# A change to a kernel

A Trainium2 kernel in raw Bass. Each change is traced through the code before it is run; then its result is given, and at the end why.

## The inputs

The reference program's inputs, by name, type and shape:

~~~text
dense_ctx: float32 [512, 16]
ids: int32 [512, 32]
tbl_0: float32 [1250, 32]
tbl_1: float32 [12500, 32]
tbl_2: float32 [1250, 32]
tbl_3: float32 [1000, 32]
tbl_4: float32 [125000, 32]
tbl_5: float32 [1000, 32]
tbl_6: float32 [12500, 32]
tbl_7: float32 [1250, 32]
tbl_8: float32 [12500, 32]
tbl_9: float32 [12500, 32]
tbl_10: float32 [1000, 32]
tbl_11: float32 [1250, 32]
tbl_12: float32 [125000, 32]
tbl_13: float32 [12500, 32]
tbl_14: float32 [125000, 32]
tbl_15: float32 [1000, 32]
tbl_16: float32 [125000, 32]
tbl_17: float32 [1250, 32]
tbl_18: float32 [12500, 32]
tbl_19: float32 [125000, 32]
tbl_20: float32 [125000, 32]
tbl_21: float32 [12500, 32]
tbl_22: float32 [1000, 32]
tbl_23: float32 [1250, 32]
tbl_24: float32 [125000, 32]
tbl_25: float32 [1250, 32]
tbl_26: float32 [1250, 32]
tbl_27: float32 [1250, 32]
tbl_28: float32 [1250, 32]
tbl_29: float32 [1000, 32]
tbl_30: float32 [1000, 32]
tbl_31: float32 [1000, 32]
W_top1: float32 [272, 512]
b_top1: float32 [512]
W_top2: float32 [512, 256]
b_top2: float32 [256]
W_top3: float32 [256, 1]
L0_rec_filter_0: float32 [1, 1024, 128]
L0_rec_filter_1: float32 [1, 4096, 128]
~~~

## The kernel

This version passes the check below. Lines that stand in the diff are not repeated here, as marked.

~~~python
from contextlib import ExitStack
import concourse.bass as bass
from concourse import mybir
ALU = mybir.AluOpType
ACT = mybir.ActivationFunctionType
F32 = mybir.dt.float32
F32R = mybir.dt.float32r
I32 = mybir.dt.int32
P = 128
N_IN_FLIGHT = 4
def cin_tower(nc, dense_ctx, ids, tables, W_top1, b_top1, W_top2, b_top2, W_top3,
              filter_0, filter_1, eye, fold_scale, out):
    B, D_CTX = dense_ctx.shape
    F = ids.shape[1]
    D = tables[0].shape[1]
    N = filter_0.shape[2]
    H1 = W_top1.shape[1]
    H2 = W_top2.shape[1]
    BT = B // P
    DC = 4
    C = DC * P
    CPB = D // DC
    CHUNKS = BT * CPB
    ROWS = F + 16
    KT = 4
    J = N // 32
    G = F // 4
    GS = G // 2
# ... lines 29 to 34 stand in the diff
    xt = nc.dram_tensor("xt_scratch", (CHUNKS, ROWS, C), F32).ap()
    w0_mm = nc.dram_tensor("w0_second_index_twice", (F, 2 * F, N), F32).ap()
    w0_hh = nc.dram_tensor("w0_first_index_twice", (2 * F, F, N), F32).ap()
    CH = ROWS * C
    with ExitStack() as ctx:
        def sb(name, shape, dt=F32):
            return ctx.enter_context(nc.sbuf_tensor(name, shape, dt))
        def psum(name, shape):
            return ctx.enter_context(nc.psum_tensor(name, shape, F32))
        def sem(name):
            return ctx.enter_context(nc.semaphore(name))
# ... lines 46 to 52 stand in the diff
        idx = sb("idx", [P, F], I32)
        emb = sb("emb", [P, F * D])
        emb_sorted = sb("emb_sorted", [P, CPB, F * DC])
        xt_stage = sb("xt_stage", [P, CPB, P])
        xa = sb("xa", [P, 2, G, C])
        xb = sb("xb", [P, KT, C])
        xm = sb("xm", [P, C])
        x16 = sb("x16", [3 * F, 2, C])
        prev = sb("prev", [P, 2, C])
        prev_rep = sb("prev_rep", [P, 2, J, C])
        relu1 = sb("relu1", [P, 2, C])
        hi = sb("hi", [P, R, 2, C], F32R)
        lo = sb("lo", [P, R, 2, C], F32R)
        whole = sb("whole", [P, R, 2, C])
        small = sb("small", [3 * F, C])
        small_split = sb("small_split", [3 * F, C], F32R)
        w1_raw = sb("w1_raw", [P, J, GS, N])
        w1_hi = sb("w1_hi", [P, J, GS, N], F32R)
        w1_lo = sb("w1_lo", [P, J, GS, N], F32R)
        w1_whole = sb("w1_whole", [P, J, G - GS, N])
        w0_a = sb("w0_a", [P, KT, N])
        w0_b = sb("w0_b", [P, KT, N])
        w0_hi = sb("w0_hi", [P, KT, N], F32R)
        w0_lo = sb("w0_lo", [P, KT, N], F32R)
        w16 = sb("w16", [3 * F, N])
        w16_split = sb("w16_split", [3 * F, N], F32R)
        sum0 = sb("sum0", [P, C])
        sum1 = sb("sum1", [P, C])
        half_sum = sb("half_sum", [P, 2, 2 * P])
        pooled0 = sb("pooled0", [P, BT, P])
        pooled1 = sb("pooled1", [P, BT + 1, P])
        ctx_in = sb("ctx_in", [P, BT, D_CTX])
        ctx_t = sb("ctx_t", [D_CTX, B])
        wt1_sb = sb("wt1_sb", [P, 2, H1])
        wt1_ctx = sb("wt1_ctx", [D_CTX, H1])
        wt2_sb = sb("wt2_sb", [P, H1 // P, H2])
        wt3_sb = sb("wt3_sb", [P, H2 // P])
        bt1_sb = sb("bt1_sb", [P, H1 // P])
        bt2_sb = sb("bt2_sb", [P, H2 // P])
# ... lines 92 to 97 stand in the diff
        w0_loaded = sem("w0_loaded")
        w1_loaded = sem("w1_loaded")
        tower_loaded = sem("tower_loaded")
# ... lines 101 to 112 stand in the diff
        product_ready = sem("product_ready")
        hi_ready = sem("hi_ready")
        lo_ready = sem("lo_ready")
        split_used = sem("split_used")
        small_ready = sem("small_ready")
        small_hi_ready = sem("small_hi_ready")
        small_lo_ready = sem("small_lo_ready")
        whole_ready = sem("whole_ready")
        whole_free = sem("whole_free")
        l0_done = sem("l0_done")
        l0_evacuated = sem("l0_evacuated")
        l1_cleared = sem("l1_cleared")
        l1_evacuated = sem("l1_evacuated")
        summed0 = sem("summed0")
        summed1 = sem("summed1")
        folded0 = sem("folded0")
        folded1 = sem("folded1")
        ctx_turned = sem("ctx_turned")
        ctx_ready = sem("ctx_ready")
        tower_mm = sem("tower_mm")
        tower_relu = sem("tower_relu")
        y_ready = sem("y_ready")
        y_written = sem("y_written")
# ... lines 136 to 148 stand in the diff
        def dram(tensor, offset, dims):
            return bass.AP(tensor.tensor, offset, dims)
        block = ctx.enter_context(nc.Block())
        @block.sync
        def _(sp):
            sp.dma_start(idx[:], ids[0:P, :]).then_inc(ids_loaded, 16)
            sp.dma_start(identity[:], eye).then_inc(consts_loaded, 16)
            sp.dma_start(halves[:], fold_scale).then_inc(consts_loaded, 16)
            sp.dma_start(ctx_in[:], dense_ctx.rearrange("(t p) f -> p t f", p=P)).then_inc(consts_loaded, 16)
            for j in range(J):
                for g in range(G):
                    dst = w1_raw[:, j, g, :] if g < GS else w1_whole[:, j, g - GS, :]
                    src = dram(filter_1, (g * N + 32 * j) * N, [[N, 32], [G * N * N, 4], [1, N]])
                    sp.dma_start(dst, src).then_inc(w1_loaded, 16)
            def work_out(x):
                return sp.snap(sp.to_reg(x))
# ... lines 165 to 185 stand in the diff
            def replicate_prev(q):
                for j in range(J):
# ... lines 188 to 203 stand in the diff
                    c_plus_2, prev_copies = value(c + 2), value(J * c + 1)
                    wholes, wholes_after = value(L1_PAIRS * c + 1), value(L1_PAIRS * (c + 1))
                    products_after = value(split_base(c) + L1_PAIRS)
                    if not last:
                        sp.wait_ge(small_ready, c_plus_2)
                        load_l0(next_but_one)
                    if not (last and par):
                        sp.wait_ge(l0_evacuated, c_plus_2)
                        sp.wait_ge(prev_in_psum, prev_copies)
                        sp.wait_ge(whole_ready, wholes)
                        replicate_prev(1 - par)
                    if not last:
# ... lines 216 to 235 stand in the diff
            def fold(which, total, summed, count, folded, before, dst):
                pool.wait_ge(summed, count)
                pool.tensor_tensor(half_sum[:, which, :], total[:, 0:2 * P], total[:, 2 * P:C],
                                   ALU.add).then_inc(folded, 1)
# ... lines 240 to 245 stand in the diff
                for k in range(L1_PAIRS):
                    j, g = k // (GS // 2), GS + 2 * (k % (GS // 2))
                    if k == 0:
                        pool.wait_ge(xa_loaded[par], 16 * (bt * (CPB // 2) + dg // 2 + 1))
                        pool.wait_ge(prev_replicated[par], 16 * J * (bt * (CPB // 2) + dg // 2 + 1))
                    pool.wait_ge(whole_free, L1_PAIRS * c + k + 1)
# ... lines 252 to 259 stand in the diff
                            pool.wait_ge(folded1, 2 * bt + 2)
                            pool.tensor_tensor(sum1[:], relu1[:, 0, :], relu1[:, 1, :], ALU.add).then_inc(summed1, 2)
                        else:
                            pool.wait_ge(summed1, c + 2)
                            pool.tensor_tensor(sum1[:], sum1[:], relu1[:, par, :], ALU.add).then_inc(summed1, 1)
                        if dg == 0:
                            fold(1, sum1, summed1, c + 3, folded1, 2 * bt, pooled1[:, bt, :])
                    if k == 5 and dg != CPB - 1:
                        pool.wait_ge(l0_evacuated, c + 2)
                        if dg == 0:
                            pool.wait_ge(folded0, 2 * bt + 1)
                            pool.tensor_tensor(sum0[:], prev[:, 0, :], prev[:, 1, :], ALU.add).then_inc(summed0, 2)
                        else:
                            pool.wait_ge(summed0, c + 2)
# ... lines 274 to 290 stand in the diff
                act.dma_start(dram(w0_mm, r * F * N, [[2 * F * N, F], [1, F * N]]),
                              dram(filter_0, 0, [[F * N, F], [1, F * N]])).then_inc(w0_doubled, 16)
                act.dma_start(dram(w0_hh, r * F * F * N, [[F * N, F], [1, F * N]]),
                              dram(filter_0, 0, [[F * N, F], [1, F * N]])).then_inc(w0_doubled, 16)
            act.wait_ge(w0_doubled, 64)
            act.dma_start(w0_a[:], dram(w0_mm, 0, [[(2 * F + 1) * N, F], [KT * N, 4], [1, KT * N]])).then_inc(
                w0_loaded, 16)
            for t in range(KT):
                act.dma_start(w0_b[:, t, :], dram(w0_hh, t * F * N, [[(F + 1) * N, F], [KT * F * N, 4], [1, N]])
                              ).then_inc(w0_loaded, 16)
            for r in range(3):
                act.dma_start(w16[F * r:F * (r + 1)], dram(w0_mm, 16 * N, [[(2 * F + 1) * N, F], [1, N]])).then_inc(
                    w0_loaded, 16)
            act.dma_start(wt1_sb[:], W_top1[0:2 * P, :].rearrange("(t p) n -> p t n", p=P)).then_inc(tower_loaded, 16)
            act.dma_start(wt1_ctx[:], W_top1[2 * N:2 * N + D_CTX, :]).then_inc(tower_loaded, 16)
            act.dma_start(wt2_sb[:], W_top2.rearrange("(t p) n -> p t n", p=P)).then_inc(tower_loaded, 16)
            with nc.allow_non_contiguous_dma(reason="a few hundred words, once"):
                act.dma_start(wt3_sb[:], W_top3.rearrange("(t p) n -> p (t n)", p=P)).then_inc(tower_loaded, 16)
                act.dma_start(bt1_sb[:], b_top1.rearrange("(t p) -> p t", p=P)).then_inc(tower_loaded, 16)
                act.dma_start(bt2_sb[:], b_top2.rearrange("(t p) -> p t", p=P)).then_inc(tower_loaded, 16)
            act.wait_ge(w0_loaded, 16 * (KT + 4))
            act.activation(w16_split[:], w16[:], ACT.Copy).then_inc(w_hi_ready, 1)
            act.wait_ge(w0_folded, 2)
            act.activation(w0_hi[:], w0_a[:], ACT.Copy).then_inc(w_hi_ready, 1)
            act.wait_ge(w1_loaded, 16 * J * G)
# ... lines 316 to 334 stand in the diff
            def small_high(c):
                act.wait_ge(small_ready, c + 1)
                act.activation(small_split[:], small[:], ACT.Copy).then_inc(small_hi_ready, 1)
# ... lines 338 to 356 stand in the diff
                    if k % 2 == 0:
                        j = k // 2 + 1
                        if j < J:
                            act.wait_ge(product_ready, base + k if k else base - L0_PAIRS)
                            act.activation(prev_ps[:, j % 2, :], prev_rep[:, par, j, :], ACT.Copy).then_inc(
                                prev_in_psum, 1)
                        elif not (last and par):
                            act.wait_ge(product_ready, base + k)
                            act.wait_ge(prev_replicated[1 - par], 16 * J * (it + 1 + par))
                            act.activation(prev_ps[:, 0, :], prev_rep[:, 1 - par, 0, :], ACT.Copy).then_inc(
                                prev_in_psum, 1)
                    act.wait_ge(split_used, base + k - R + 1)
                    split_high(base + k, b0 + k)
                    if k == 1:
                        act.wait_ge(l1_cleared, 1)
                        act.wait_ge(whole_free, L1_PAIRS * c + R)
                        act.wait_ge(summed1, c + 1)
                        act.activation(relu1[:, par, :], acc1[:], ACT.Relu).then_inc(l1_evacuated, 1)
# ... lines 375 to 390 stand in the diff
            act.wait_ge(summed1, CHUNKS + 1)
            act.activation(relu1[:, 0, :], acc1[:], ACT.Relu).then_inc(l1_evacuated, 1)
            act.wait_ge(tower_loaded, 16 * 6)
            for q in range(H1 // P):
# ... lines 395 to 402 stand in the diff
            act.activation(y, acc0[0:1, :], ACT.Copy).then_inc(y_ready, 1)
        @block.vector
        def _(dve):
            dve.memset(acc1[:], 0.0).then_inc(l1_cleared, 1)
            dve.wait_ge(consts_loaded, 48)
            dve.wait_ge(w0_loaded, 16 * (4 + KT))
            dve.tensor_tensor(w0_a[:], w0_a[:], w0_b[:], ALU.add).then_inc(w0_folded, 1)
            dve.wait_ge(w0_folded, 1)
            dve.tensor_scalar(w0_a[:, 0, :], w0_a[:, 0, :], halves[:, 0:1], None, ALU.mult).then_inc(w0_folded, 1)
            dve.wait_ge(w0_folded, 2)
            dve.wait_ge(w_hi_ready, 2)
            dve.tensor_tensor(w0_lo[:], w0_a[:], w0_hi[:].bitcast(F32), ALU.subtract).then_inc(w_lo_ready, 1)
            low_third = w16_split[2 * F:3 * F]
            dve.tensor_tensor(low_third, w16[2 * F:3 * F], low_third.bitcast(F32), ALU.subtract).then_inc(w_lo_ready, 1)
            dve.wait_ge(w_hi_ready, 3)
            dve.tensor_tensor(w1_lo[:], w1_raw[:], w1_hi[:].bitcast(F32), ALU.subtract).then_inc(w_lo_ready, 1)
            def low(n, slot):
# ... lines 420 to 447 stand in the diff
                pairs = L1_PAIRS if last else PAIRS
                dve.wait_ge(xa_loaded[par], 16 * (it + 1))
                for k in range(pairs):
                    dve.wait_ge(lo_ready, base + k - 1)
                    if k < L1_PAIRS:
                        j, g = k // 2, 2 * (k % 2)
                        if k % 2 == 0:
                            dve.wait_ge(prev_in_psum, J * c + j + 1)
                        dve.tensor_tensor(prod[:, (b0 + k) % 2], xa[:, par, g:g + 2, :],
                                          prev_ps[:, j % 2, None, :].to_broadcast([P, 2, C]),
# ... lines 458 to 464 stand in the diff
                        low(base + k - 1, b0 + k - 1)
                if not last:
                    dve.wait_ge(small_lo_ready, c + 2)
                    small_product()
                dve.wait_ge(split_used, base + pairs - R)
                low(base + pairs - 1, b0 + pairs - 1)
                if not last:
                    small_low(c + 2)
            with dve.Fori(0, CHUNKS // 2 - 1) as it:
                for par in range(2):
# ... lines 475 to 480 stand in the diff
            pe.wait_ge(consts_loaded, 48)
            for t in range(BT):
# ... lines 483 to 496 stand in the diff
                return pe.matmul(acc, w_lo, v_hi, start=False, stop=stop)
            def layer0(c, n, slot):
                for t in range(KT):
                    if t % 2 == 0:
                        pe.wait_ge(lo_ready, n + t // 2 + 1)
                    s = (slot + t // 2) % R
                    mm = three_passes(acc0[:], w0_hi[:, t, :], w0_lo[:, t, :], hi[:, s, t % 2, :],
                                      lo[:, s, t % 2, :], t == 0, False)
                    if t % 2 == 1:
# ... lines 506 to 517 stand in the diff
                for k in range(L1_PAIRS):
                    j, g = k // 2, 2 * (k % 2)
                    s = (b0 + k) % R
                    pe.wait_ge(lo_ready, base + k + 1)
                    for u in range(2):
                        mm = three_passes(acc1[:], w1_hi[:, j, g + u, :], w1_lo[:, j, g + u, :],
                                          hi[:, s, u, :], lo[:, s, u, :], k == 0 and u == 0, False)
                    mm.then_inc(split_used, 1)
                    pe.wait_ge(whole_ready, L1_PAIRS * c + k + 1)
                    for u in range(2):
# ... lines 528 to 559 stand in the diff
            mm.then_inc(tower_mm, 1)
def kernel(**inputs):
    import numpy as np
    import concourse.bacc as bacc
    from concourse.bass_utils import run_bass_kernel_spmd
    nc = bacc.Bacc("TRN2", target_bir_lowering=False, num_devices=1)
    arrays = {}
    def given(name, a):
        arrays[f"in_{name}"] = np.ascontiguousarray(a)
        a = arrays[f"in_{name}"]
        return nc.dram_tensor(f"in_{name}", a.shape, mybir.dt.from_np(a.dtype), kind="ExternalInput").ap()
    n_fields = inputs["ids"].shape[1]
    scale = np.ones((P, 1), np.float32)
    scale[::4] = 0.5
    args = [given("dense_ctx", inputs["dense_ctx"]), given("ids", inputs["ids"]),
            [given(f"tbl_{f}", inputs[f"tbl_{f}"]) for f in range(n_fields)]]
    args += [given(n, inputs[n]) for n in ("W_top1", "b_top1", "W_top2", "b_top2", "W_top3",
                                           "L0_rec_filter_0", "L0_rec_filter_1")]
    args += [given("eye", np.eye(P, dtype=np.float32)), given("fold_scale", scale)]
    y = nc.dram_tensor("y", (inputs["ids"].shape[0], 1), F32, kind="ExternalOutput").ap()
    cin_tower(nc, *args, y)
    r = run_bass_kernel_spmd(nc, [arrays], core_ids=[0])
    return r.results[0]["y"]
~~~

## The check

Each version is built for the chip and then run in the instruction-level simulator with its race detector on. The run must end, and the outputs must be finite and agree with the reference within bounds. A version can fail by a data race, a semaphore race, a deadlock, NaN or inf, wrong values, a read of memory that it has not written, or a refusal by the build. The simulator fills memory that was never written with NaN and refuses most reads of bytes that still belong to an earlier tile. The race detector takes semaphore waits and drains, with what follows from them, as order. Queue order serves between TensorE's matmuls and transposes, except in the row-tile case below; on another engine it does not order a compute instruction's write after an earlier compute instruction's read, whatever the distance. It also counts as data races, when nothing orders them, two engines on one PSUM bank and 32-partition quadrant, reads included; two matmuls from different row tiles of one tiling mode into one bank and quadrant; and two Pool instructions in which different Q7 cores both read or both write the same 16 partitions, the cores being counted from each operand's start partition. A wait on an engine's compute instruction covers its earlier compute instructions. Most reads of SBUF or PSUM bytes last written under another tensor's name are refused, padding included.

## Change 1, to the kernel above

~~~diff
--- before.py
+++ after.py
@@ -29,6 +29,7 @@
     L1_PAIRS = J * GS // 2
     L0_PAIRS = KT // 2
     PAIRS = L1_PAIRS + L0_PAIRS
+    EARLY = 3 * F // 4
     R = N_IN_FLIGHT
     assert (F, D, N, B % P) == (32, 32, 128, 0)
     assert (2 * PAIRS) % R == 0 and (2 * L0_PAIRS) % R == 0 and L1_PAIRS % R == 0
@@ -46,7 +47,6 @@
         acc0 = psum("acc0", [P, C])
         acc1 = psum("acc1", [P, C])
         prev_ps = psum("prev_ps", [P, 2, C])
-        turn_ps = prev_ps[:, 1, :]
         prod = psum("prod", [P, 2, 2, C])
         identity = sb("identity", [P, P])
         halves = sb("halves", [P, 1])
@@ -92,6 +92,9 @@
         h1 = xa[:, 0, 0:H1 // P, :]
         h2 = xa[:, 1, 0:H2 // P, :]
         y = small[0:1, :]
+        first_xb = prev_rep[:, 1]
+        first_xm = relu1[:, 1, :]
+        first_x16 = whole[0:3 * F, R - 1]
         ids_loaded = sem("ids_loaded")
         consts_loaded = sem("consts_loaded")
         w0_doubled = sem("w0_doubled")
@@ -101,12 +104,14 @@
         w0_folded = sem("w0_folded")
         w_hi_ready = sem("w_hi_ready")
         w_lo_ready = sem("w_lo_ready")
+        gathered_first = sem("gathered_first")
         gathered = sem("gathered")
         sorted_d = sem("sorted_d")
         transposed = sem("transposed")
         xt_staged = sem("xt_staged")
         xt_written = sem("xt_written")
         l0_loaded = sem("l0_loaded")
+        l0_chunk_1_loaded = sem("l0_chunk_1_loaded")
         xa_loaded = [sem(f"xa_loaded_{q}") for q in range(2)]
         prev_replicated = [sem(f"prev_replicated_{q}") for q in range(2)]
         prev_in_psum = sem("prev_in_psum")
@@ -136,13 +141,13 @@
         def split_base(c):
             return 2 * L0_PAIRS + PAIRS * c
         LAST_BASE = split_base(CHUNKS - 2) + L1_PAIRS
-        def loop_chunks(eng, body, prep, begin=None):
+        def loop_chunks(eng, body, begin=None):
             with eng.Fori(0, BT - 1) as bt:
                 if begin:
                     begin(bt + 1)
-                with eng.Fori(0, CPB // 2 - 1) as pair:
+                with eng.Fori(0, CPB // 2 - 2) as pair:
                     body(bt * (CPB // 2) + pair)
-                prep(bt + 1)
+                body(bt * (CPB // 2) + (CPB // 2 - 2), bt + 1)
                 body(bt * (CPB // 2) + (CPB // 2 - 1))
             with eng.Fori((BT - 1) * (CPB // 2), CHUNKS // 2 - 1) as half:
                 body(half)
@@ -165,21 +170,17 @@
             def load_ids(bt):
                 at = bt * (P * F) if isinstance(bt, int) else work_out(bt * (P * F))
                 sp.dma_start(idx[:], dram(ids, at, [[F, P], [1, F]])).then_inc(ids_loaded, 16)
-            def write_xt(bt):
-                value = int if isinstance(bt, int) else work_out
-                first = bt * (CPB * CH)
-                staged, written = value(2 * bt + 2), value(32 * bt + 32)
-                sp.wait_ge(xt_staged, staged)
-                sp.dma_start(dram(xt, first, [[P, P], [CH, CPB], [1, P]]), xt_stage[:]).then_inc(xt_written, 16)
-                sp.dma_start(dram(xt, first + F * C, [[P, 64], [CH, CPB], [1, P]]),
-                             xt_stage[0:64]).then_inc(xt_written, 16)
-                sp.wait_ge(xt_written, written)
-            def load_l0(at):
-                sp.dma_start(xb[:], dram(xt, at, [[C, F], [KT * C, 4], [1, KT * C]])).then_inc(l0_loaded, 16)
-                sp.dma_start(xm[:], dram(xt, at, [[C, F], [0, 4], [1, C]])).then_inc(l0_loaded, 16)
-                for r in range(3):
-                    sp.dma_start(x16[F * r:F * (r + 1)], dram(xt, at, [[C, F], [16 * C, 2], [1, C]])
-                                 ).then_inc(l0_loaded, 16)
+            def write_xt(first, half):
+                at = first + half * (CPB // 2 * CH)
+                part = xt_stage[:, CPB // 2 * half:CPB // 2 * (half + 1), :]
+                sp.dma_start(dram(xt, at, [[P, P], [CH, CPB // 2], [1, P]]), part).then_inc(xt_written, 16)
+                sp.dma_start(dram(xt, at + F * C, [[P, 64], [CH, CPB // 2], [1, P]]), part[0:64]).then_inc(xt_written, 16)
+            def load_l0(at, x_b=xb[:], x_m=xm[:], x_16=x16[:], done=l0_loaded):
+                sp.dma_start(x_b, dram(xt, at, [[C, F], [KT * C, 4], [1, KT * C]])).then_inc(done, 16)
+                sp.dma_start(x_m, dram(xt, at, [[C, F], [0, 4], [1, C]])).then_inc(done, 16)
+                for s in range(2):
+                    sp.dma_start(x_16[:, s, :], dram(xt, at + 16 * C * s, [[0, 3], [C, F], [1, C]])).then_inc(
+                        done, 16)
             def load_xa(at, q):
                 sp.dma_start(xa[:, q], dram(xt, at, [[0, 32], [G * C, 4], [1, G * C]])).then_inc(
                     xa_loaded[q], 16)
@@ -188,16 +189,22 @@
                     part = prev[32 * j:32 * (j + 1), q, :]
                     src = bass.AP(part.tensor, part.offset, [list(part.ap[0]), [0, 4], [1, C]])
                     sp.dma_start(prev_rep[:, q, j, :], src).then_inc(prev_replicated[q], 16)
-            write_xt(0)
+            sp.wait_ge(xt_staged, 1)
+            write_xt(0, 0)
+            sp.wait_ge(xt_written, 32)
             load_l0(0)
+            load_l0(CH, first_xb, first_xm, first_x16, l0_chunk_1_loaded)
             load_xa(0, 0)
-            sp.wait_ge(small_ready, 1)
-            load_l0(CH)
+            sp.wait_ge(xt_staged, 2)
+            write_xt(0, 1)
             load_xa(CH, 1)
             sp.wait_ge(l0_evacuated, 1)
             replicate_prev(0)
-            def two_chunks(it, last=False):
+            def two_chunks(it, next_bt=None, last=False):
                 value = int if last else work_out
+                if next_bt is not None:
+                    first = next_bt * (CPB * CH)
+                    staged, written = value(2 * next_bt + 2), value(64 * next_bt + 64)
                 for par in range(2):
                     c = 2 * it + par
                     next_but_one = (c + 2) * CH
@@ -216,20 +223,26 @@
                         sp.wait_ge(product_ready, products_after)
                         sp.wait_ge(whole_ready, wholes_after)
                         load_xa(next_but_one, par)
-            loop_chunks(sp, two_chunks, write_xt, load_ids)
+                if next_bt is not None:
+                    sp.wait_ge(xt_staged, staged)
+                    write_xt(first, 0)
+                    write_xt(first, 1)
+                    sp.wait_ge(xt_written, written)
+            loop_chunks(sp, two_chunks, load_ids)
             two_chunks(CHUNKS // 2 - 1, last=True)
             sp.wait_ge(y_ready, 1)
             sp.dma_start(out.rearrange("b o -> o b"), y).then_inc(y_written, 16)
             sp.wait_ge(y_written, 16)
         @block.gpsimd
         def _(pool):
-            def gather(fields):
+            def gather(fields, done=gathered):
                 for f in fields:
                     pool.indirect_dma_start(
                         emb[:, D * f:D * (f + 1)], None, tables[f],
-                        bass.IndirectOffsetOnAxis(ap=idx[:, f:f + 1], axis=0)).then_inc(gathered, 16)
+                        bass.IndirectOffsetOnAxis(ap=idx[:, f:f + 1], axis=0)).then_inc(done, 16)
             pool.wait_ge(ids_loaded, 16)
-            gather(range(F))
+            gather(range(EARLY), gathered_first)
+            gather(range(EARLY, F))
             pool.memset(sum0[:], 0.0).then_inc(summed0, 1)
             pool.memset(half_sum[:, 0, :], 0.0).then_inc(folded0, 1)
             pool.memset(sum1[:], 0.0).then_inc(summed1, 2)
@@ -240,6 +253,7 @@
                 pool.wait_ge(folded, before + 1)
                 pool.tensor_tensor(dst, half_sum[:, which, 0:P], half_sum[:, which, P:2 * P],
                                    ALU.add).then_inc(folded, 1)
+            GATHER_STEPS = 4 * L1_PAIRS + L1_PAIRS // 2
             def chunk(bt, dg, gathers):
                 c = bt * CPB + dg
                 par = dg % 2
@@ -252,8 +266,9 @@
                     pool.tensor_tensor(
                         whole[:, k % R], xa[:, par, g:g + 2, :],
                         prev_rep[:, par, j, None, :].to_broadcast([P, 2, C]), ALU.mult).then_inc(whole_ready, 1)
-                    if gathers:
-                        gather(gathers[k * len(gathers) // L1_PAIRS:(k + 1) * len(gathers) // L1_PAIRS])
+                    if gathers and dg * L1_PAIRS + k < GATHER_STEPS:
+                        step = dg * L1_PAIRS + k
+                        gather(range(F * step // GATHER_STEPS, F * (step + 1) // GATHER_STEPS))
                     if k == 2 and dg != 1:
                         pool.wait_ge(l1_evacuated, c + 1)
                         if dg == 2:
@@ -274,17 +289,14 @@
                             pool.tensor_tensor(sum0[:], sum0[:], prev[:, 1 - par, :], ALU.add).then_inc(summed0, 1)
                         if dg == CPB - 2:
                             fold(0, sum0, summed0, c + 3, folded0, 2 * bt + 1, pooled0[:, bt, :])
+            pool.wait_ge(small_ready, 2)
             with pool.Fori(0, BT - 1) as bt:
                 pool.wait_ge(ids_loaded, 16 * (bt + 2))
-                pool.wait_ge(sorted_d, bt + 1)
+                pool.wait_ge(sorted_d, bt + 2)
                 for dg in range(CPB):
-                    chunk(bt, dg, range(F * dg // (CPB - 2), F * (dg + 1) // (CPB - 2)) if dg < CPB - 2 else None)
+                    chunk(bt, dg, True)
             for dg in range(CPB):
-                chunk(BT - 1, dg, None)
-            pool.wait_ge(l1_evacuated, CHUNKS + 1)
-            pool.wait_ge(summed1, CHUNKS + 2)
-            pool.tensor_tensor(sum1[:], sum1[:], relu1[:, 0, :], ALU.add).then_inc(summed1, 1)
-            fold(1, sum1, summed1, CHUNKS + 3, folded1, 2 * BT, pooled1[:, BT, :])
+                chunk(BT - 1, dg, False)
         @block.scalar
         def _(act):
             for r in range(2):
@@ -316,19 +328,12 @@
             act.activation(w1_hi[:], w1_raw[:], ACT.Copy).then_inc(w_hi_ready, 1)
             act.wait_ge(ctx_turned, 1)
             act.activation(ctx_t[:], acc0[0:D_CTX, :], ACT.Copy).then_inc(ctx_ready, 1)
-            def stage_xt(bt):
-                act.wait_ge(gathered, 16 * F * (bt + 1))
-                if not isinstance(bt, int):
-                    act.wait_ge(transposed, 2 * bt)
-                act.activation(emb_sorted[:].rearrange("b g (h d) -> b g h d", h=F),
-                               emb[:].rearrange("b (h g d) -> b g h d", h=F, g=CPB),
+            def sort_d(fields):
+                act.activation(emb_sorted[:, :, DC * fields.start:DC * fields.stop].rearrange("b g (h d) -> b g h d", d=DC),
+                               emb[:, D * fields.start:D * fields.stop].rearrange("b (h g d) -> b g h d", g=CPB, d=DC),
                                ACT.Copy).then_inc(sorted_d, 1)
-                for half in range(2):
-                    act.wait_ge(transposed, 2 * bt + half + 1)
-                    if half == 0 and not isinstance(bt, int):
-                        act.wait_ge(xt_written, 32 * bt)
-                    act.activation(xt_stage[:, 4 * half:4 * half + 4, :], turn_ps, ACT.Copy).then_inc(xt_staged, 1)
-                act.wait_ge(xt_staged, 2 * bt + 2)
+            def stage_xt(half, src):
+                act.activation(xt_stage[:, 4 * half:4 * half + 4, :], src, ACT.Copy).then_inc(xt_staged, 1)
             def split_high(n, slot):
                 act.wait_ge(product_ready, n + 1)
                 act.activation(hi[:, slot % R], prod[:, slot % 2], ACT.Copy).then_inc(hi_ready, 1)
@@ -338,19 +343,25 @@
             def relu_l0(c, q):
                 act.wait_ge(l0_done, c + 1)
                 act.activation(prev[:, q, :], acc0[:], ACT.Relu).then_inc(l0_evacuated, 1)
-            stage_xt(0)
-            for c in range(2):
-                if c == 1:
-                    act.wait_ge(small_lo_ready, 1)
-                    act.wait_ge(l0_done, 1)
-                for k in range(L0_PAIRS):
-                    split_high(L0_PAIRS * c + k, L0_PAIRS * c + k)
-                small_high(c)
-                if c == 0:
-                    relu_l0(0, 0)
+            act.wait_ge(gathered_first, 16 * EARLY)
+            sort_d(slice(0, EARLY))
+            act.wait_ge(gathered, 16 * (F - EARLY))
+            sort_d(slice(EARLY, F))
+            for half in range(2):
+                act.wait_ge(transposed, half + 1)
+                stage_xt(half, prod[:, half, 0, :])
+            split_high(0, 0)
+            split_high(1, 1)
+            small_high(0)
+            split_high(2, 2)
+            relu_l0(0, 0)
+            split_high(3, 3)
+            act.wait_ge(small_lo_ready, 1)
+            act.wait_ge(l0_done, 1)
+            small_high(1)
             act.wait_ge(prev_replicated[0], 16 * J)
             act.activation(prev_ps[:, 0, :], prev_rep[:, 0, 0, :], ACT.Copy).then_inc(prev_in_psum, 1)
-            def chunk(it, par, base, last):
+            def chunk(it, par, base, last, next_bt=None):
                 c = 2 * it + par
                 b0 = PAIRS * par if not last else (PAIRS * 0 if par == 0 else L1_PAIRS)
                 for k in range(L1_PAIRS):
@@ -375,16 +386,27 @@
                     if k == 3 and not (last and par):
                         act.wait_ge(summed0, c + 1)
                         relu_l0(c + 1, 1 - par)
+                    if k == 2 and next_bt is not None:
+                        act.wait_ge(gathered, 16 * F * next_bt + 16 * (F - EARLY))
+                        act.wait_ge(transposed, 2 * next_bt)
+                        sort_d(slice(0, F))
+                    if k == 6 and next_bt is not None:
+                        act.wait_ge(transposed, 2 * next_bt + 1)
+                        act.wait_ge(xt_written, 64 * next_bt)
+                        stage_xt(0, acc0[:])
                 if not last:
                     for k in range(L1_PAIRS, PAIRS):
                         act.wait_ge(split_used, base + k - R + 1)
                         split_high(base + k, b0 + k)
+                        if k == L1_PAIRS and next_bt is not None:
+                            act.wait_ge(transposed, 2 * next_bt + 2)
+                            stage_xt(1, acc0[:])
                     act.wait_ge(l0_done, c + 2)
                     small_high(c + 2)
-            def two_chunks(it):
+            def two_chunks(it, next_bt=None):
                 for par in range(2):
-                    chunk(it, par, split_base(2 * it + par), False)
-            loop_chunks(act, two_chunks, stage_xt)
+                    chunk(it, par, split_base(2 * it + par), False, next_bt if par else None)
+            loop_chunks(act, two_chunks)
             chunk(CHUNKS // 2 - 1, 0, split_base(CHUNKS - 2), True)
             chunk(CHUNKS // 2 - 1, 1, LAST_BASE, True)
             act.wait_ge(whole_free, L1_PAIRS * CHUNKS + R)
@@ -395,8 +417,8 @@
                 act.wait_ge(tower_mm, q + 1)
                 act.activation(h1[:, q, :], prod[:, q // 2, q % 2, :], ACT.Relu,
                                bias=bt1_sb[:, q:q + 1]).then_inc(tower_relu, 1)
+            act.wait_ge(tower_mm, H1 // P + H2 // P)
             for q in range(H2 // P):
-                act.wait_ge(tower_mm, H1 // P + q + 1)
                 act.activation(h2[:, q, :], prev_ps[:, q, :], ACT.Relu,
                                bias=bt2_sb[:, q:q + 1]).then_inc(tower_relu, 1)
             act.wait_ge(tower_mm, H1 // P + H2 // P + 1)
@@ -420,28 +442,32 @@
                 dve.wait_ge(hi_ready, n + 1)
                 dve.tensor_tensor(lo[:, slot % R], prod[:, slot % 2], hi[:, slot % R].bitcast(F32),
                                   ALU.subtract).then_inc(lo_ready, 1)
-            def product_l0(t, slot):
-                dve.tensor_tensor(prod[:, slot % 2], xb[:, 2 * t:2 * t + 2, :],
-                                  xm[:, None, :].to_broadcast([P, 2, C]), ALU.mult).then_inc(product_ready, 1)
-            def small_product():
-                dve.tensor_tensor(small[:], x16[:, 0, :], x16[:, 1, :], ALU.mult).then_inc(small_ready, 1)
+            def product_l0(t, slot, x_b=xb[:], x_m=xm[:]):
+                dve.tensor_tensor(prod[:, slot % 2], x_b[:, 2 * t:2 * t + 2, :],
+                                  x_m[:, None, :].to_broadcast([P, 2, C]), ALU.mult).then_inc(product_ready, 1)
+            def small_product(x_16=x16[:]):
+                dve.tensor_tensor(small[:], x_16[:, 0, :], x_16[:, 1, :], ALU.mult).then_inc(small_ready, 1)
             def small_low(c):
                 dve.wait_ge(small_hi_ready, c + 1)
                 low_third = small_split[F:2 * F]
                 dve.tensor_tensor(low_third, small[F:2 * F], low_third.bitcast(F32),
                                   ALU.subtract).then_inc(small_lo_ready, 1)
-            for c in range(2):
-                n = L0_PAIRS * c
-                dve.wait_ge(l0_loaded, 80 * (c + 1))
-                if c:
-                    dve.wait_ge(lo_ready, n)
-                    dve.wait_ge(small_lo_ready, 1)
-                product_l0(0, n)
-                product_l0(1, n + 1)
-                small_product()
-                low(n, n)
-                low(n + 1, n + 1)
-                small_low(c)
+            dve.wait_ge(l0_loaded, 64)
+            product_l0(0, 0)
+            product_l0(1, 1)
+            small_product()
+            low(0, 0)
+            low(1, 1)
+            small_low(0)
+            dve.wait_ge(l0_chunk_1_loaded, 64)
+            dve.wait_ge(lo_ready, 2)
+            product_l0(0, 2, first_xb, first_xm)
+            product_l0(1, 3, first_xb, first_xm)
+            dve.wait_ge(small_lo_ready, 1)
+            small_product(first_x16)
+            low(2, 2)
+            low(3, 3)
+            small_low(1)
             def chunk(it, par, base, last):
                 c = 2 * it + par
                 b0 = PAIRS * par if not last else (PAIRS * 0 if par == 0 else L1_PAIRS)
@@ -458,7 +484,7 @@
                                           ALU.mult).then_inc(product_ready, 1)
                     else:
                         if k == L1_PAIRS:
-                            dve.wait_ge(l0_loaded, 80 * (c + 3))
+                            dve.wait_ge(l0_loaded, 64 * (c + 2))
                         product_l0(k - L1_PAIRS, b0 + k)
                     if k:
                         dve.wait_ge(split_used, base + k - R)
@@ -475,6 +501,14 @@
                     chunk(it, par, split_base(2 * it + par), False)
             chunk(CHUNKS // 2 - 1, 0, split_base(CHUNKS - 2), True)
             chunk(CHUNKS // 2 - 1, 1, LAST_BASE, True)
+            dve.wait_ge(l1_evacuated, CHUNKS + 1)
+            dve.wait_ge(summed1, CHUNKS + 2)
+            dve.tensor_tensor(sum1[:], sum1[:], relu1[:, 0, :], ALU.add).then_inc(summed1, 1)
+            dve.wait_ge(summed1, CHUNKS + 3)
+            dve.tensor_tensor(half_sum[:, 1, :], sum1[:, 0:2 * P], sum1[:, 2 * P:C], ALU.add).then_inc(folded1, 1)
+            dve.wait_ge(folded1, 2 * BT + 1)
+            dve.tensor_tensor(pooled1[:, BT, :], half_sum[:, 1, 0:P], half_sum[:, 1, P:2 * P],
+                              ALU.add).then_inc(folded1, 1)
         @block.tensor
         def _(pe):
             pe.sem_inc(whole_free, R)
@@ -483,14 +517,10 @@
                 turn = pe.transpose(acc0[0:D_CTX, P * t:P * (t + 1)], ctx_in[:, t, :], identity[:])
             turn.then_inc(ctx_turned, 1)
             pe.wait_ge(ctx_ready, 1)
-            def transpose_x(bt):
-                pe.wait_ge(sorted_d, bt + 1)
-                for half in range(2):
-                    if half == 1:
-                        pe.wait_ge(xt_staged, 2 * bt + 1)
-                    for q in range(4):
-                        turn = pe.transpose(turn_ps[:, P * q:P * (q + 1)], emb_sorted[:, 4 * half + q, :], identity[:])
-                    turn.then_inc(transposed, 1)
+            def transpose_x(dst, half):
+                for q in range(4):
+                    turn = pe.transpose(dst[:, P * q:P * (q + 1)], emb_sorted[:, 4 * half + q, :], identity[:])
+                turn.then_inc(transposed, 1)
             def three_passes(acc, w_hi, w_lo, v_hi, v_lo, start, stop):
                 pe.matmul(acc, w_hi, v_hi, start=start, stop=False)
                 pe.matmul(acc, w_hi, v_lo, start=False, stop=False)
@@ -506,12 +536,14 @@
                         mm.then_inc(split_used, 1)
                 pe.wait_ge(small_lo_ready, c + 1)
                 pe.matmul(acc0[:], w16_split[:], small_split[:], start=False, stop=True).then_inc(l0_done, 1)
-            transpose_x(0)
+            pe.wait_ge(sorted_d, 2)
+            for half in range(2):
+                transpose_x(prod[:, half, 0, :], half)
             pe.wait_ge(w_lo_ready, 3)
             layer0(0, 0, 0)
             pe.wait_ge(l0_evacuated, 1)
             layer0(1, L0_PAIRS, L0_PAIRS)
-            def chunk(it, par, base, last):
+            def chunk(it, par, base, last, next_bt=None):
                 c = 2 * it + par
                 b0 = PAIRS * par if not last else (PAIRS * 0 if par == 0 else L1_PAIRS)
                 pe.wait_ge(l1_evacuated, c + 1)
@@ -528,32 +560,40 @@
                         mm = pe.matmul(acc1[:], w1_whole[:, j, g + u, :], whole[:, k % R, u, :],
                                        start=False, stop=k == L1_PAIRS - 1 and u == 1)
                     mm.then_inc(whole_free, 1)
+                    if k == 1 and next_bt is not None:
+                        pe.wait_ge(l0_evacuated, c + 2)
+                        pe.wait_ge(sorted_d, next_bt + 2)
+                        transpose_x(acc0, 0)
+                    if k == 4 and next_bt is not None:
+                        pe.wait_ge(xt_staged, 2 * next_bt + 1)
+                        transpose_x(acc0, 1)
                 if not last:
                     pe.wait_ge(l0_evacuated, c + 2)
+                    if next_bt is not None:
+                        pe.wait_ge(xt_staged, 2 * next_bt + 2)
                     layer0(c + 2, base + L1_PAIRS, b0 + L1_PAIRS)
-            def two_chunks(it):
+            def two_chunks(it, next_bt=None):
                 for par in range(2):
-                    chunk(it, par, split_base(2 * it + par), False)
-            def prep(bt):
-                pe.wait_ge(product_ready, split_base(bt * CPB) + (L1_PAIRS - 3 * PAIRS))
-                transpose_x(bt)
-            loop_chunks(pe, two_chunks, prep)
+                    chunk(it, par, split_base(2 * it + par), False, next_bt if par else None)
+            loop_chunks(pe, two_chunks)
             chunk(CHUNKS // 2 - 1, 0, split_base(CHUNKS - 2), True)
             chunk(CHUNKS // 2 - 1, 1, LAST_BASE, True)
             pe.wait_ge(tower_loaded, 16 * 6)
+            pe.wait_ge(folded0, 2 * BT + 1)
+            for q in range(H1 // P):
+                pe.matmul(prod[:, q // 2, q % 2, :], wt1_sb[:, 0, P * q:P * (q + 1)], pooled0[:], start=True, stop=False)
+                pe.matmul(prod[:, q // 2, q % 2, :], wt1_ctx[:, P * q:P * (q + 1)], ctx_t[:], start=False, stop=False)
             pe.wait_ge(folded1, 2 * BT + 2)
             for q in range(H1 // P):
-                cols = slice(P * q, P * (q + 1))
-                a = prod[:, q // 2, q % 2, :]
-                pe.matmul(a, wt1_sb[:, 0, cols], pooled0[:], start=True, stop=False)
-                pe.matmul(a, wt1_ctx[:, cols], ctx_t[:], start=False, stop=False)
-                pe.matmul(a, wt1_sb[:, 1, cols], pooled1[:, 1:BT + 1, :], start=False, stop=True).then_inc(tower_mm, 1)
-            for q in range(H2 // P):
-                for t in range(H1 // P):
-                    pe.wait_ge(tower_relu, t + 1)
+                pe.matmul(prod[:, q // 2, q % 2, :], wt1_sb[:, 1, P * q:P * (q + 1)], pooled1[:, 1:BT + 1, :],
+                          start=False, stop=True).then_inc(tower_mm, 1)
+            for t in range(H1 // P):
+                pe.wait_ge(tower_relu, t + 1)
+                for q in range(H2 // P):
                     mm = pe.matmul(prev_ps[:, q, :], wt2_sb[:, t, P * q:P * (q + 1)], h1[:, t, :],
                                    start=t == 0, stop=t == H1 // P - 1)
-                mm.then_inc(tower_mm, 1)
+                    if t == H1 // P - 1:
+                        mm.then_inc(tower_mm, 1)
             for t in range(H2 // P):
                 pe.wait_ge(tower_relu, H1 // P + t + 1)
                 mm = pe.matmul(acc0[0:1, :], wt3_sb[:, t:t + 1], h2[:, t, :], start=t == 0, stop=t == H2 // P - 1)
~~~

### Trace

1. The diff, in order.
- Constants: `EARLY = 3 * F // 4` = 24. `turn_ps` (a view of `prev_ps`) is removed.
- Views: `first_xb` = `prev_rep[:, 1]`, `first_xm` = `relu1[:, 1, :]`, `first_x16` = `whole[0:96, 3]`. New semaphores `gathered_first` and `l0_chunk_1_loaded`.
- `loop_chunks`: the prep for the next batch tile moves into the third pair's body.
- SP: `write_xt` writes one half (4 of 8 chunks); `load_l0` uses 4 DMAs (64 counts) instead of 5; the start-up is reordered.
- Pool: gathers are split and spread over `GATHER_STEPS` = 36; it waits `small_ready` 2; the final fold leaves Pool.
- ACT: `sort_d` and `stage_xt` are split up; at start-up staging reads `prod[:, half, 0, :]`, later `acc0`.
- DVE: start-up is unrolled, `l0_loaded` counts become 64, and it takes over the final fold of `sum1`.
- PE: transposes go into `prod` or `acc0`; the tower matmuls are reordered.

2. Sizes. D = 32 and DC = 4 give CPB = 8 and C = 512. L1_PAIRS = J*GS//2 = 4*4/2 = 8, L0_PAIRS = 2, PAIRS = 10, R = 4. `prod` is [P, 2, 2, 512] fp32, four banks. `acc0`, `acc1` and `prev_ps` take the other four, eight in total. No SBUF tensor is added.

3. New form of `load_l0`. Each `x_16[:, s, :]` covers 96 partitions by 512 words; the source `[[0, 3], [C, F], [1, C]]` names 3*32*512 words in the same order. s = 1 starts 16 rows on, as the old `[16 * C, 2]` did. Four DMAs give 64. Chunk 0 waits 64; body c = 0 waits `64 * (c + 2)` = 128 for chunk 2; c = 1 waits 192. Chunk 1 has its own semaphore with 64. The counts agree.

4. Are the borrowed buffers safe?
- `first_xb` is overwritten by `replicate_prev(1)`, issued in c = 0 after `sp.wait_ge(small_ready, c_plus_2)` = 2. The second `small_product` follows both chunk 1 products on DVE, and a wait on it covers them.
- `first_x16` is `whole[:, 3]`, first written by Pool after `pool.wait_ge(small_ready, 2)`.
- `first_xm` is first rewritten by ACT in chunk 1, behind products that follow the start-up.
- Reads go through the same tensor names as the writes. These close.

5. Start-up `prod`, half 0. PE runs `transpose_x(prod[:, half, 0, :], half)` for both halves after `sorted_d` 2. ACT waits `transposed` 1, then reads `prod[:, 0, 0, :]` and raises `xt_staged` to 1. SP waits `xt_staged` 1, writes half 0, waits `xt_written` 32 and issues `load_l0(0)`. DVE waits `l0_loaded` 64 and writes `prod[:, 0]` in `product_l0(0, 0)`. The chain transpose, stage, write, load, product orders that reuse.

6. Start-up `prod`, half 1. Does the same chain reach `prod[:, 1, 0, :]`? PE writes it in the second set of transposes and raises `transposed` to 2. ACT reads it in `stage_xt(1, prod[:, 1, 0, :])`, which raises `xt_staged` to 2. DVE writes it in `product_l0(1, 1)`, since slot 1 % 2 = 1 selects both banks of `prod[:, 1]`.
The DVE lines before it are `dve.wait_ge(l0_loaded, 64)` and `product_l0(0, 0)`. The 64 comes from `load_l0(0)`, which SP issues behind `xt_staged` 1 and `xt_written` 32 only; `sp.wait_ge(xt_staged, 2)` stands after `load_l0(0)`, the chunk 1 load and `load_xa(0, 0)`.

7. Could an earlier DVE wait supply the order? Its printed waits are `consts_loaded`, `w0_loaded`, `w0_folded`, `w_hi_ready` 2 and 3. The last is raised by ACT's copy to `w1_hi`, before `sort_d` and both `stage_xt` calls, so it covers nothing later. `hi_ready` is waited inside `low(0, 0)`, after `product_l0(1, 1)`. Nothing puts the DVE write after ACT's half 1 read, or after PE's half 1 transposes. The Trainium skill (PSUM page) says engines sharing a bank and quadrant must be kept apart by semaphores, since the hardware does not arbitrate. The DMA round trips between them give time in practice, but the check counts waits, not time. This is an unordered write after read, and a bank conflict by rule.

8. `xt` in DRAM, half 1. SP issues `write_xt(0, 1)` and goes on to `load_xa(CH, 1)` with no wait. Chunk 1 lies in half 0, so that load is covered by `xt_written` 32. Chunks 4 to 7 lie in half 1. At it = 1, par = 0, c = 2 and `next_but_one` is 4*CH, so `load_l0(next_but_one)` reads chunk 4.
Its wait is `small_ready` 4. The next SP wait on `xt_written` is `written` = 64*1 + 64 = 128 at the end of it = 2. ACT's `xt_written` 64 is at k == 6 of the second chunk of it = 2, also later. The load of chunk 4 therefore waits for no `xt_written` count that covers the DMAs that wrote it. The DMA page of the Trainium skill says that two DMAs on one queue are not ordered and only the completion semaphore shows that data has landed. A second race on DRAM is possible.

9. Later batch tiles. `write_xt` for both halves is followed by `xt_written` 64*next_bt + 64 inside it = 2. Chunk 8 is first loaded at c = 6 of it = 3, after it. That path closes.

10. `acc0` in the steady state, c = 5 for next_bt = 1. PE waits `l0_evacuated` 7, then transposes after its k = 1 work. ACT raises that count at k = 3 and stages half 0 at k = 6. PE's second transpose waits `xt_staged` 3, and `layer0` waits `xt_staged` 4, raised at ACT's k = 8. ACT at k = 8 needs `split_used` base + 5, which PE raises at its k = 4 before waiting for the stage; ACT at k = 6 needs base + 3, raised at PE's k = 2. No cycle appears.
`sort_d` at k = 2 wants `gathered` 256*2 + 16*8 for F = 32: 16*32*1 + 16*8 = 640. Start-up gives 128 and the next tile's 32 gathers give 512, total 640. The last gather step is 35, at dg = 4, k = 3, before c = 5. Agreed; the 256*2 is simply 512.

11. The tail. DVE waits `l1_evacuated` CHUNKS + 1 and `summed1` CHUNKS + 2, then adds, folds and waits `folded1` 2*BT + 1. PE waits `folded1` 2*BT + 2 before using `pooled1`. Its earlier writes to `prod` follow `folded0` 2*BT + 1, the fold raised in the last tile's dg = 6 chunk. ACT and DVE still use `prod` in the last chunk, but PE has by then passed `lo_ready` for every last pair; DVE's `low` reads both `prod` and ACT's `hi`, whose copies it waited for. This closes.

12. Weighing. The transpose results in `prod[:, 1, 0, :]` against `product_l0(1, 1)` are unordered on every schedule and come first, in the start-up. The unwaited half 1 write of `xt` may be a second race, met at c = 2. Neither needs wrong data to be reported, and no deadlock or build refusal was found ahead of them. The forecast is a data race.

Verdict before the run: it fails with a data race (chance of passing: 4 in 100).

### Result

The version failed with a data race.

~~~text
PsumBankConflict: PSUM bank conflict (core 0): DVE WRITE(prod) and the earlier PE WRITE(prod) both use PSUM bank 6, partitions 0-31, and nothing orders them: the earlier instruction is PE instruction #12 and engine DVE is only synchronized with PE instructions through #8.
Prior Instruction I-2702 :  PE Matmult out=[dt.float32@prod_set+1408:[[2048, 128], [1, 128]]] in=[dt.float32@identity_set:[[128, 128], [1, 128]], dt.float32@emb_sorted_set+896:[[1024, 128], [1, 128]]] start_tensor_calc=True stop_tensor_calc=True is_transpose=True tile_size=(128, 128) tile_position=(0, 0)  update:S[transposed]++1
Current Instruction I-2343 : DVE TensorTensor out=[dt.float32@prod_set+1024:[[2048, 128], [1, 1024]]] in=[dt.float32@xb_set+1024:[[2048, 128], [1, 1024]], dt.float32@xm_set:[[512, 128], [0, 2], [1, 512]]] op=AluOpType.mult  update:S[product_ready]++1
~~~

## Trying a fix

Step 6 found this: PE instruction #12, the last transpose into `prod[:, 1, 0, :]` in bank 6, meets `product_l0(1, 1)`, while DVE is synchronized with PE only through #8. DVE needs `xt_staged` 2, which also covers ACT's read. Step 8's doubt is met too: SP waits for `xt_written` 64 before chunk 4's load.

~~~diff
--- before.py
+++ after.py
@@ -199,4 +199,5 @@
             write_xt(0, 1)
             load_xa(CH, 1)
+            sp.wait_ge(xt_written, 64)
             sp.wait_ge(l0_evacuated, 1)
             replicate_prev(0)
@@ -455,4 +456,5 @@
             dve.wait_ge(l0_loaded, 64)
             product_l0(0, 0)
+            dve.wait_ge(xt_staged, 2)
             product_l0(1, 1)
             small_product()
~~~

ACT raises `xt_staged` to 2 after waiting for `transposed` 2 and reading the second half, so both PE and ACT are ordered before the DVE write. ACT stages both halves before its first split, so no cycle forms. The four start-up writes give exactly 64 on `xt_written`, and later writes come after that wait. The main risk is a further race in the reordered steady state or tail. Chance of passing: 85 in 100.

The patched version passed the check.

The pass confirms that the two waits build without deadlock and leave no reported race; it proves neither hunk alone, least of all the DRAM wait (not run on a chip). The patch cures the fault and keeps the change. It gives up overlap: `product_l0(1, 1)` waits for half 1's staging, and SP holds `replicate_prev(0)` until half 1 has landed, though only the loads of chunks 4 to 7 need that.

## Why change 1 failed

The check orders two engines on one PSUM bank and quadrant only by waits and drains, with what follows from them, and the Trainium skill's PSUM page makes such an overlap a real hardware error. The old code kept the start-up transposes in `turn_ps`, a part of `prev_ps`, away from `prod`. On a chip the DMA round trips before DVE's write probably leave room, but nothing guarantees it (not run).

The trace in hindsight. The forecast of a data race was right. Steps 6 and 7 decided it: the first followed `l0_loaded` back to `xt_staged` 1, the second ruled out DVE's earlier waits. Step 7's "unordered write after read" names ACT's pair; the reported pair is write after write, which step 7 also reached in "or after PE's half 1 transposes".

Step 8's "A second race on DRAM" was never shown by a run: the failing run stopped on the PSUM pair, and the patched version already held the wait for it. `small_ready` 4 does follow DVE's wait on `xa_loaded[1]`, raised by a DMA issued after `write_xt(0, 1)`. That is a count of another DMA. Nothing orders DMAs across engines, but each engine's increment lands only after its earlier writes, so a later DMA of the queue on the same engines covers the earlier writes with its full count; their own count, `xt_written`, shows it directly. The added wait uses it. The pass leaves steps 9 to 11 without a reported fault.

To carry over. When scratch use moves into a PSUM buffer that another engine soon fills, trace that engine's wait back for each half of the buffer: here a count earned by half 0 let DVE write half 1's bank.
